# A change to a kernel

A Trainium2 kernel in raw Bass. Each change is traced through the code before it is run; then its result is given, and at the end why.

## The inputs

From the reference program:

~~~python
kernel_name = 'mk_flamingo_gated_d2_seqx_r4_41f237'
~~~

The reference program's inputs, by name, type and shape:

~~~text
x: float32 [2, 1024, 256]
ctx_1024: float32 [2, 77, 256]
fside_BxSxS2_0: float32 [2, 1024, 77]
g_xattn: float32 [2]
g_ffn: float32 [2]
L0_xattn_w_q: float32 [256, 256]
L0_xattn_w_k: float32 [256, 256]
L0_xattn_w_v: float32 [256, 256]
L0_xattn_w_o: float32 [256, 256]
L0_ffn_w1: float32 [1024, 256]
L0_ffn_w2: float32 [256, 1024]
L1_xattn_Wq: float32 [256, 256]
L1_xattn_bq: float32 [256]
L1_xattn_Wk: float32 [256, 256]
L1_xattn_bk: float32 [256]
L1_xattn_Wv: float32 [256, 256]
L1_xattn_bv: float32 [256]
L1_xattn_Wo: float32 [256, 256]
L1_xattn_bo: float32 [256]
L1_xattn_distance_scaling: float32 []
L1_ffn_router_w: float32 [8, 256]
L1_ffn_router_b: float32 [8]
L1_ffn_w1: float32 [8, 256, 1024]
L1_ffn_b1: float32 [8, 1024]
L1_ffn_w2: float32 [8, 1024, 256]
L1_ffn_b2: float32 [8, 256]
L1_ffn_gamma: float32 [256]
L1_ffn_beta: float32 [256]
~~~

## The kernel

This version passes the check below. Parts that the changes do not touch are left out, as marked.

~~~python
import numpy as np
from contextlib import ExitStack
import concourse.bass as bass
from concourse import mybir
F32, F16 = mybir.dt.float32, mybir.dt.float16
ALU = mybir.AluOpType
ACT = mybir.ActivationFunctionType
AX = mybir.AxisListType
B, S, D, H, KEYS, HID = 2, 1024, 256, 16, 77, 1024
HD = D // H
N = B * S
NT = N // 128
UR = 256
NU = N // UR
UPB = NU // B
DK = D // 128
FK = HID // 128
HH = H // 2
TPH = 5
KR = -(-HH * KEYS // TPH)
KC = KR * TPH
VW = HD + 1
VH0 = [t * KR // KEYS for t in range(TPH)]
VHN = [min(HH, ((t + 1) * KR - 1) // KEYS + 1) - VH0[t] for t in range(TPH)]
SLOTS = max(VHN)
GH = 4
QB = 2 * HD
QM = 3 * QB
# ... lines 29 to 35 stand in the diff
SK = 16.0
SSC = SY * SK / HD ** -0.5
SM = 1024.0
SV = 64.0
# ... lines 40 to 45 left out
def build(nc, io):
    es = ExitStack()
    with es:
        def sb(name, shape, dt=F32):
            return es.enter_context(nc.sbuf_tensor(name, shape, dt))
        def sem(name):
            return es.enter_context(nc.semaphore(name))
        id32 = sb("id32", [128, 128])
# ... lines 54 to 56 left out
        hmask = sb("hmask", [128, HH], F16)
        selb = sb("selb", [128, KC], F16)
        sel = selb[0:KEYS, :]
        pmask = sb("pmask", [128, 2])
# ... lines 61 to 63 left out
        wraw = {}
        wspace = sb("wspace", [128, 2, 4, DK, D])
        space = sb("space", [128, 4 * HID])
        for l in (0, 1):
            for w in "qkvo":
                wraw[l, w] = wspace[:, l, "kvqo".index(w), :, :]
        whl = {}
        for w in "qo":
            whl[1, w] = [sb(f"w{w}1_{p}", [128, DK, D], F16) for p in ("hi", "lo")]
        tw_raw = sb("tw_raw", [128, 2, DK * HID])
        tw1_raw = tw_raw[:, 0, :].rearrange("p (c n) -> p c n", c=DK)
        tw2_raw = tw_raw[:, 1, :].rearrange("p (c n) -> p c n", c=FK)
        ew1_raw = space[:, 0:2 * HID].rearrange("p (c n) -> p c n", c=DK)
        ew2_raw = space[:, 2 * HID:].rearrange("p (c n) -> p c n", c=FK)
# ... lines 78 to 83 stand in the diff
        orow = sb("orow", [128, 2, D])
        NSC = 5
        bc = sb("bc", [128, NSC + 2 * D])
# ... lines 87 to 93 left out
        bN = sb("bN", [128, NT, KEYS], F16)
        bb = sb("bb", [128, N], F16)
        bT = [bb[0:KEYS, :], sb("bT_lo", [KEYS, N], F16)]
        k32 = sb("k32", [128, DK, B * KEYS])
        ksp = [sb(f"ksp_{p}", [128, DK, B * KEYS], F16) for p in ("hi", "lo")]
# ... lines 99 to 107 stand in the diff
        xTf = sb("xTf", [128, NU, DK, UR])
        xTs = xTf[:, :, :, :].rearrange("p u c r -> p (u c r)").bitcast(F16).rearrange(
            "p (u a c r) -> p u a c r", u=NU, a=2, c=DK)
        q = [sb(f"q_{p}", [128, 2, DK, UR], F16) for p in ("hi", "lo")]
        mx = sb("mx", [128, 2, H + 128]);
        mT = sb("mT", [H, 2, UR], F16)
        p32b = sb("p32", [128, 4 * 2 * UR])
        p32 = p32b[0:KR, :].rearrange("p (n t r) -> p n t r", n=4, t=2)
        pp = [sb(f"pp_{p}", [128, 2 * 2 * TPH * UR], F16) for p in ("hi", "lo")]
# ... lines 117 to 128 left out
        hqT = wspace[:, 1].rearrange("p a b c -> p (a b c)").bitcast(F16).rearrange("p (a j c r) -> p a j c r", a=2, j=2, c=FK)
        eh32 = h32[:, :, :].rearrange("p a (b c r) -> p (a b) c r", b=2, c=2)
        ehT = [t[:, 0:2 * FK * UR].rearrange("p (a c r) -> p a c r", a=2, c=FK) for t in pp]
        y32, xgb = [hq1[:, i, :].rearrange("p (a j d) -> p a j d", a=2, j=2) for i in (0, 1)]
        def psum(name, banks):
            return es.enter_context(nc.psum_tensor(name, [128, banks, 512], F32))
        psD2, psBE, psA = psum("psD", 2), psum("psBE", 2), psum("psA", 4)
# ... lines 136 to 141 stand in the diff
            return (psD2, psBE)[n % 2][:, :, :].rearrange("p b c -> p (b c)")
        def hTps(j):
            return psA[:, j, :][:, :].bitcast(F16)[:, 0:FK * 128].rearrange("p (c r) -> p c r", c=FK)
        def lnb(u):
            return {1: psG, 3: psA[:, 1, :], 5: psA[:, 1, :]}.get(u, psX)
        def itb(l, u):
            return psX if l == 0 and u >= NU - 4 else psQ
        def acc_(u):
            return psA[:, 2 - u % 2, :]
        def eps_(n):
            return (psD2[:, 0, :], psD2[:, 1, :], psBE[:, 0, :], psBE[:, 1, :])[n % 4]
        d_x = [sem(f"d_x{u}") for u in range(NU)]
        d_ctx = sem("d_ctx"); d_row = sem("d_row"); d_col = sem("d_col")
        d_w = {k: sem(f"d_w{k[1]}{k[0]}") for k in wraw}
        d_tw1 = sem("d_tw1"); d_tw2 = sem("d_tw2"); d_ew1 = sem("d_ew1"); d_ew2 = sem("d_ew2")
        d_dist = sem("d_dist")
        d_out = [sem(f"d_out{i}") for i in (0, 1)]
# ... lines 159 to 168 stand in the diff
        n_dve, n_pool = [0], [0]
        s_var = sem("s_var"); s_rs = sem("s_rs")
        class Stage:
            def __init__(self, tag, names):
                self.s = {n: sem(f"{n}_{tag}") for n in names.split()}
            def __getitem__(self, n):
                return self.s[n]
        A = [Stage(f"a{l}", "pq pm pmT psc ppv poT pwo pxT qhi qlo mx mTc exp phi plo norm oTh oTl res fac app xn dq q1 xTh xTl")
             for l in (0, 1)]
# ... lines 178 to 184 stand in the diff
        def parts(u):
            return [xTs[:, u, i, :, :] for i in (0, 1)]
        block = es.enter_context(nc.Block())
        @block.sync
        def _(sp):
            def load_x(u):
                sp.dma_start(xs[:, 2 * u:2 * u + 2, :],
                             io["x"][u * UR:(u + 1) * UR, :].rearrange("(t p) d -> p t d", p=128)).then_inc(d_x[u], 16)
# ... lines 193 to 218 stand in the diff
                if l == 1 and u == 0:
                    sp.wait_ge(A[0]["psc"], 5 * NU)
                ge(sp, a["psc"], 5 * (u - NQ + 1))
                for p in (0, 2):
# ... lines 223 to 229 stand in the diff
            def shift_rows(l, u):
# ... lines 231 to 238 stand in the diff
            load_x(1)
            load_w(0, "qvo")
            for u in (2, 3):
                load_x(u)
            sp.dma_start(distN[:, :, :], io["distN"].rearrange("(t p) k -> p t k", p=128)).then_inc(d_dist, 16)
            sp.dma_start(distT[:, :], io["distT"]).then_inc(d_dist, 16)
# ... lines 245 to 257 stand in the diff
            sp.dma_start(tw2_raw[:, :, :], io["tw2"].rearrange("(c p) n -> p c n", p=128)).then_inc(d_tw2, 16)
            query_blocks(0, 1)
            shift_rows(0, 1)
            query_blocks(0, 2)
            load_w(1, "kv")
            shift_rows(0, 2)
            query_blocks(0, 3)
            load_w(1, "qo")
            shift_rows(0, 3)
            for u in range(4, NU):
                query_blocks(0, u)
# ... lines 269 to 275 stand in the diff
            sp.dma_start(ew2_raw[:, :, :], io["ew2"][0].rearrange("(c p) n -> p c n", p=128)).then_inc(d_ew2, 16)
            for u in range(NU):
                query_blocks(1, u)
                shift_rows(1, u)
            for u in range(NU):
                sp.wait_ge(E["out"], u + 1)
                sp.dma_start(io["out"][u * UR:(u + 1) * UR, :].rearrange("(t p) d -> p t d", p=128),
                             y32[:, u % 2, :, :]).then_inc(d_out[u % 2], 16)
            for i in (0, 1):
                sp.wait_ge(d_out[i], 16 * NU // 2)
        @block.gpsimd
        def _(pool):
            def link(i):
                n_pool[0] += 1
                i.then_inc(c_pool, 1)
                pool.wait_ge(c_pool, n_pool[0])
            def diag(t, v):
# ... lines 293 to 306 stand in the diff
            def factors(n, scale):
                rsqrt(n)
                g = lns[:, n % 4, :, :]
                pool.wait_ge(s_rs, n + 1)
                link(nc.gpsimd.tensor_tensor(g[:, 2, :], g[:, 1, :], g[:, 1, :], ALU.mult))
                link(nc.gpsimd.tensor_tensor(g[:, 3, :], g[:, 0, :], g[:, 2, :], ALU.mult))
                link(nc.gpsimd.tensor_scalar(g[:, 4, :], g[:, 3, :], -0.5 * scale, 1.5 * scale, ALU.mult, ALU.add))
                link(nc.gpsimd.tensor_tensor(g[:, 5, :], g[:, 4, :], g[:, 1, :], ALU.mult))
# ... lines 315 to 327 left out
            def normalise(n, out, u, scale):
                g = factors(n, scale)
                link(nc.gpsimd.tensor_tensor(out, xs[:, 2 * u:2 * u + 2, :],
                                             mv[:, n % 4, :, 0:1].to_broadcast([128, 2, D]), ALU.subtract))
                return nc.gpsimd.tensor_tensor(out, out, g[:, 5, :].unsqueeze(2).to_broadcast([128, 2, D]), ALU.mult)
            nc.gpsimd.memset(epsc[:, 1:2], 1e-9)
            nc.gpsimd.memset(epsc[:, 3:4], MAGIC)
            nc.gpsimd.memset(epsc[:, 4:5], MAGICQ)
# ... lines 336 to 355 stand in the diff
                                            base=-QL, pattern=[[0, 2], [-1, KEYS - BLO]], channel_multiplier=1)
            i.then_inc(s_const, 1)
            link(nc.gpsimd.memset(selb[:, :], 0.0))
            selv = selb[:, 0:HH * KEYS].rearrange("p (h k) -> p h k", h=HH)
            link(nc.gpsimd.affine_select(out=selv, in_=selv, compare_op=ALU.not_equal, fill=SM, base=0,
                                         pattern=[[0, HH], [-1, KEYS]], channel_multiplier=1))
            nc.gpsimd.affine_select(out=selv[:, :, 0:BLO], in_=selv[:, :, 0:BLO], compare_op=ALU.not_equal, fill=SM,
                                    base=-KEYS, pattern=[[0, HH], [-1, BLO]], channel_multiplier=1)
# ... lines 364 to 370 stand in the diff
            for t in range(TPH):
                v = vm[:, t, :]
                at = KR * t - KEYS * VH0[t]
                link(nc.gpsimd.affine_select(out=v, in_=v, compare_op=ALU.is_ge, fill=0.0, base=at,
                                             pattern=[[-KEYS, SLOTS]], channel_multiplier=1))
                i = nc.gpsimd.affine_select(out=v, in_=v, compare_op=ALU.is_ge, fill=0.0, base=KEYS - 1 - at,
                                            pattern=[[KEYS, SLOTS]], channel_multiplier=-1)
                if t < TPH - 1:
                    link(i)
            i.then_inc(s_const, 1)
            diag(id16, 1.0)
            def plo(l, u, r):
# ... lines 383 to 388 left out
                nc.gpsimd.tensor_tensor(pl[:, u % 2, 2 * r:2 * r + 2, :], p32[:, n % 4, :, :],
                                        ph[:, u % 2, 2 * r:2 * r + 2, :], ALU.subtract).then_inc(a["plo"], 1)
# ... lines 391 to 402 left out
                if s == 3:
                    diag(idm, SM)
            pool.wait_ge(s_gsc, 3)
# ... lines 406 to 414 stand in the diff
                                        orow[:, 0:1, :].to_broadcast([128, 2, D]), ALU.add).then_inc(F["xb"], 1)
            pool.wait_ge(s_tw, 8)
            for s in range(NU + 4):
                attn_slot(1, s)
            for u in range(NU):
# ... lines 420 to 425 left out
                nc.gpsimd.tensor_tensor(xnk[:, 2 * u:2 * u + 2, :], xnk[:, 2 * u:2 * u + 2, :],
                                        orow[:, 1:2, :].to_broadcast([128, 2, D]), ALU.add).then_inc(E["xb"], 1)
                factors_dve(4 * NU + u, E["fac"])
        @block.scalar
        def _(act):
# ... lines 431 to 437 stand in the diff
                        i = a_(k32[:, c, :], src, ACT.Copy, scale=SK)
                    else:
                        i = a_(k32[:, c, :], src, ACT.Identity, scale=SK, bias=bks[:, c:c + 1])
                i.then_inc(s_k32, 1)
            def tables_v(l):
                act.wait_ge(s_vp, l + 1)
                ge(act, s_v, l)
                a_(v32[:, :, :], psA[0:KEYS, 1 - l, :].rearrange("p (b d) -> p b d", b=B), ACT.Copy,
                   scale=SV).then_inc(s_v32, 1)
            def xT_hi(stage, u, bank=psX):
                act.wait_ge(stage["pxT"], u + 1)
                a_(xTs[:, u, 0, :, :], bank[:, :].rearrange("p (c r) -> p c r", c=DK), ACT.Copy).then_inc(stage["xTh"], 1)
            def ln0_transposed(u):
                act.wait_ge(L0["pxT"], u + 1)
                a_(xTf[:, u, :, :].rearrange("p c r -> p (c r)"), (psG if u == 1 else lnb(u))[:, :],
# ... lines 453 to 478 stand in the diff
                for j in (0, 1):
# ... lines 480 to 486 stand in the diff
                if (s, r) in ((1, 4), (2, 4), (3, 1)):
                    ln0_transposed(2 * s + 1)
# ... lines 489 to 492 left out
                if s == 1 and r in (0, 2):
                    act.wait_ge(d_dist, 32)
                    t, b_ = ((distN, epsc[:, 1:2]), (distT, epsc[0:KEYS, 1:2]))[r // 2]
                    a_(t, t, ACT.Ln, bias=b_).then_inc(s_ln, 1)
                if s == 2 and r == 5:
                    act.wait_ge(d_row, 16 * 7)
                    a_(gate[:, :], bc[:, 0:4], ACT.Tanh).then_inc(s_gate, 1)
                if s in (2, 3) and r == 5:
                    k = s - 2
                    raw, w, d = ((tw1_raw, tw1, d_tw1), (tw2_raw, tw2, d_tw2))[k]
                    act.wait_ge(d, 16)
                    a_(w[:, :, :], raw[:, :, :], ACT.Abs, accum_out=wsum[:, k:k + 1]).then_inc(s_abs, 1)
                t = slice(r // 3 * NT // 2, (r // 3 + 1) * NT // 2)
                c = slice(r // 3 * N // 2, (r // 3 + 1) * N // 2)
                if s == 5 and r in (1, 4):
                    act.wait_ge(s_ln, 2)
                    act.wait_ge(s_gsc, 3)
                    a_(bN[:, t, :], distN[:, t, :], ACT.Copy, scale=dcol[:, 0:1])
                if s == 6 and r in (1, 4):
# ... lines 512 to 517 stand in the diff
                    act.wait_ge(d, 16)
                    act.wait_ge(F["pm1"], 2 * NU) if s == 3 else act.wait_ge(F["pm2"], NU)
                n = w[0].shape[1] // 2
                i = r // 3
                a_(w[0][:, i * n:(i + 1) * n, :], raw[:, i * n:(i + 1) * n, :], ACT.Copy, scale=SW).then_inc(s_sph, 1)
# ... lines 523 to 532 left out
            def outputs_hi(l, u):
# ... lines 534 to 536 left out
                a_((oTf[:, u % 2, :, :], oTs[:, u % 2, 0, :, :])[l], psX[:, :].rearrange("p (c r) -> p c r", c=DK),
                   ACT.Copy).then_inc(a["oTh"], 1)
# ... lines 539 to 560 left out
            def shifts(l, u):
# ... lines 562 to 564 left out
                a_(mT[:, u % 2, :], psBE[0:H, 0, 0:UR], ACT.Identity, scale=1.0 / SM,
                   bias=epsc[0:H, 6:7]).then_inc(a["mTc"], 1)
            def exponent(l, u, r):
                a, n = A[l], 5 * u + r
                if 0 <= u < NU:
                    act.wait_ge(a["psc"], n + 1)
                    ge(act, a["plo"], n - 3)
                    a_(p32[:, n % 4, :, :], psD[n % 2][0:KR, :].rearrange("p (t r) -> p t r", t=2),
                       ACT.Exp, scale=1.0 / SSC).then_inc(a["exp"], 1)
            def high(l, u, r):
                a, n = A[l], 5 * u + r
                if 0 <= u < NU:
                    act.wait_ge(a["exp"], n + 1)
                    ge(act, a["ppv"], 2 * (u - 1))
                    a_(ph[:, u % 2, 2 * r:2 * r + 2, :], p32[:, n % 4, :, :], ACT.Copy).then_inc(a["phi"], 1)
# ... lines 580 to 619 left out
            def ternary_hidden(u):
# ... lines 621 to 623 left out
                if u < NU:
                    for j in (0, 1):
# ... lines 626 to 631 left out
                        a_(h32[:, j, :], hps(n), ACT.Gelu, scale=dq1[:, n:n + 1]).then_inc(f["gelu"], 1)
            def ternary_transposed(u):
                f = F
                if 0 <= u < NU:
                    for j in (0, 1):
                        act.wait_ge(f["phT"], 2 * u + j + 1)
                        ge(act, f["pm2"], u - 1)
                        a_(hqT[:, u % 2, j, :, :], hTps(j), ACT.Identity, bias=epsc[:, 5:6]).then_inc(f["hTc"], 1)
# ... lines 640 to 658 left out
            def expert_hidden(u, steps=range(4)):
                e = E
                if u == 0:
                    act.wait_ge(s_spl, 6)
                act.wait_ge(A[1]["ppv"], min(2 * (NU - 1 + u), 2 * NU))
                ge(act, e["pm2"], u - 1)
                for r in steps:
# ... lines 666 to 668 left out
                    for i2 in (0, 1):
                        c = 2 * r + i2
                        i = a_(ehT[0][:, u % 2, c, :], eps_(n)[:, i2 * UR:(i2 + 1) * UR], ACT.Relu,
                               scale=1.0 / SW, bias=b1s[:, c:c + 1])
                        i = a_(eh32[:, n % 4, i2, :], eps_(n)[:, i2 * UR:(i2 + 1) * UR], ACT.Relu,
# ... lines 674 to 682 stand in the diff
                    ln0_transposed(2 * s + 2)
                if s == 2:
# ... lines 685 to 707 left out
        def _(dve):
            v = nc.vector
            def link(i):
                n_dve[0] += 1
                i.then_inc(c_dve, 1)
                dve.wait_ge(c_dve, n_dve[0])
# ... lines 714 to 729 left out
            def apply(n, out, src, r):
                for j in (0, 1):
                    i = v.tensor_scalar(out[:, j, :], src[:, j, :], mv[:, n % 4, j, 0:1], r[:, j:j + 1],
                                        ALU.subtract, ALU.mult)
                return i
            def xT_lo(stage, u, bank=psX):
                dve.wait_ge(stage["xTh"], u + 1)
                v.tensor_tensor(xTs[:, u, 1, :, :], bank[:, :].rearrange("p (c r) -> p c r", c=DK),
# ... lines 738 to 746 stand in the diff
                    dve.wait_ge(A[0]["pm"], 6 * NU)
                v.tensor_tensor(kt[:, c, b, 0:HH * KEYS].rearrange("p (h k) -> p h k", h=HH),
                                ksp[0][:, c:c + 1, b * KEYS:(b + 1) * KEYS].to_broadcast([128, HH, KEYS]),
                                hmask[:, :].unsqueeze(2).to_broadcast([128, HH, KEYS]), ALU.mult).then_inc(s_kt, 1)
            def tables_v(l, step):
                if step == 0:
                    dve.wait_ge(s_v32, l + 1)
                    ge(dve, s_vop, 4 * l)
                    link(v.tensor_copy(vsp[0][:, :, 0:D], v32[:, :, :]))
                    v.tensor_tensor(vsp[1][:, :, 0:D], v32[:, :, :], vsp[0][:, :, 0:D], ALU.subtract).then_inc(s_v, 1)
                    return
                b, hf = divmod(step - 1, 2)
                dve.wait_ge(s_vop, 4 * l + step)
                for p in (0, 1):
                    src = (psG, psX)[l][0:KR, p * 240:(p + 1) * 240].rearrange("p (t s d) -> p t s d", t=TPH, s=SLOTS)
                    i = v.tensor_tensor((vo, vlo)[p][:, b, hf, :, :, 0:HD], src,
                                        vm[:, :, :].unsqueeze(3).to_broadcast([KR, TPH, SLOTS, HD]), ALU.mult)
                i.then_inc(s_vo, 1)
                v.tensor_scalar(vo[:, b, hf, :, :, HD], vm[:, :, :], SM * SONE, None, ALU.mult).then_inc(s_vo, 1)
# ... lines 766 to 768 left out
            def ln0_apply(u, r):
                ge(dve, L0["pxT"], u - 1)
# ... lines 771 to 793 stand in the diff
                if (s, r) == (0, 1):
                    queries_lo(0, 0)
                if (s, r) == (0, 4):
                    key_rows()
            def small_columns(r):
                if r == 0:
                    dve.wait_ge(s_gate, 1)
                    dve.wait_ge(d_row, 16 * 7)
                    dve.wait_ge(d_col, 16 * 4)
# ... lines 803 to 821 left out
            def ternary_round(k, i):
                raw, w = [t[:, :, :].rearrange("p c n -> p (c n)")[:, i * 512:(i + 1) * 512]
# ... lines 824 to 826 left out
                v.scalar_tensor_tensor(w, raw, wrs[:, 0, k:k + 1], w, ALU.is_gt, ALU.subtract).then_inc(s_tw, 1)
            def bias_low(i):
                c = slice(i * N // 2, (i + 1) * N // 2)
                dve.wait_ge(s_bt, i + 1)
                v.scalar_tensor_tensor(bT[1][:, c], distT[:, c], dcol[0:KEYS, 0:1], bT[0][:, c], ALU.mult,
                                       ALU.subtract).then_inc(s_bias, 1)
            def expert_weights_low(k, i):
                raw, w = ((ew1_raw, ew1), (ew2_raw, ew2))[k]
                c = slice(i * w[0].shape[1] // 2, (i + 1) * w[0].shape[1] // 2)
                dve.wait_ge(s_sph, 2 + 2 * k + i + 1)
                v.scalar_tensor_tensor(w[1][:, c, :], raw[:, c, :], SW, w[0][:, c, :], ALU.mult,
                                       ALU.subtract).then_inc(s_spl, 1)
# ... lines 839 to 880 left out
            def divide(l, u):
# ... lines 882 to 886 left out
                v.tensor_tensor(o32[:, u % 2, :, :].rearrange("p j (h d) -> p j h d", h=H), banks[:, :, :, 0:HD],
                                rec[:, :, :].unsqueeze(3).to_broadcast([128, 2, H, HD]), ALU.mult).then_inc(a["norm"], 1)
            def attn_slot(l, s, ln):
                a = A[l]
                for r in range(6):
                    j, k = divmod(r, 3)
                    if s < NU:
                        n = 6 * s + r
                        hn = (6, 6, 4)[k]
# ... lines 896 to 903 stand in the diff
                    if r == (1 if s < NU else 0) and 0 <= s - 4 < NU:
                        residual_stats(l, s - 4, ln)
# ... lines 906 to 910 left out
                    if r == 3 and l == 1 and 0 <= u < NU:
                        dve.wait_ge(a["oTh"], u + 1)
                        v.tensor_tensor(oTs[:, u % 2, 1, :, :], psX[:, :].rearrange("p (c r) -> p c r", c=DK),
                                        oTs[:, u % 2, 0, :, :], ALU.subtract).then_inc(a["oTl"], 1)
# ... lines 915 to 922 left out
                    if l == 0 and s == 1 and 1 <= r < 5:
                        if r == 1:
                            dve.wait_ge(s_const, C_VM)
# ... lines 926 to 972 left out
            def expert_hidden(u, steps=range(4)):
                e = E
                dve.wait_ge(A[1]["ppv"], min(2 * (NU - 1 + u), 2 * NU))
                for r in steps:
# ... lines 977 to 979 left out
                    v.tensor_tensor(ehT[1][:, u % 2, 2 * r:2 * r + 2, :], eh32[:, n % 4, :, :],
                                    ehT[0][:, u % 2, 2 * r:2 * r + 2, :], ALU.subtract).then_inc(e["hlo"], 1)
# ... lines 982 to 1044 left out
            for u in (NU - 2, NU - 1):
                expert_sum(u)
                expert_norm(u)
# ... lines 1048 to 1053 stand in the diff
                        i = tr(bank[:, c * UR + j * 128:c * UR + j * 128 + 128], src[:, j, c * 128:(c + 1) * 128], id32[:, :])
# ... lines 1055 to 1067 stand in the diff
                pe.wait_ge(d_w[l, "v"], 16)
                if l == 1:
                    pe.wait_ge(d_col, 16 * 4)
                    pe.wait_ge(A[0]["xTh"], NU - 4)
                    pe.wait_ge(s_k32, 2)
                for b in range(B):
# ... lines 1074 to 1079 left out
                i.then_inc(s_vp, 1)
            def tables_vo(l, k):
                b, hf = divmod(k, 2)
                if k == 0:
                    pe.wait_ge(s_v, l + 1)
                else:
                    pe.wait_ge(s_vo, 8 * l + 2 * k - 1)
# ... lines 1087 to 1094 left out
                i.then_inc(s_vop, 1)
            def ln0_transposes(u):
# ... lines 1097 to 1099 left out
                if u == 3:
                    pe.wait_ge(s_v32, 1)
                x_transposes(xn[:, u % 2, :, :], L0["pxT"], lnb(u))
            tables_k(0)
            pe.wait_ge(s_const, C_ID)
            ln0_transposes(0)
            ln0_transposes(1)
            def scores(l, u, r):
# ... lines 1108 to 1110 left out
                if r == 0:
                    pe.wait_ge(d_q[u % NQ], QN[l] * (u // NQ + 1) + l * QN[0] * len(range(u % NQ, NU, NQ)))
                    if u == 0:
# ... lines 1114 to 1120 stand in the diff
                rows = QL if l == 0 else QL + KEYS - BLO
                for k in (0, 1):
                    hf, t = divmod(2 * r + k, TPH)
                    o = psD[n % 2][0:KR, k * UR:(k + 1) * UR]
                    first = k == 0
                    if l == 1:
# ... lines 1127 to 1133 stand in the diff
            def maxima(l, u, r):
                a, b = A[l], u // UPB
                j, k = divmod(r, 3)
                n = 6 * u + r
                if r == 0:
                    pe.wait_ge(a["qhi"], u + 1)
                    if u == 0:
                        pe.wait_ge(s_kt, 4 * l + 2)
                    if u == UPB:
                        pe.wait_ge(s_kt, 4 * l + 4)
                ge(pe, a["mx"], n - 1)
                if r == 0:
                    ge(pe, a["mTc"], u)
                hn = (6, 6, 4)[k]
                first = True
                if l == 1:
# ... lines 1150 to 1158 stand in the diff
                a, b = A[l], u // UPB
                if not 0 <= u < NU:
                    return
                if j == 0:
                    if u == 0:
                        pe.wait_ge(s_vo, 8 * l + 8)
# ... lines 1165 to 1170 left out
                for hf in (0, 1):
                    for t in range(TPH):
                        h0, hn = hf * HH + VH0[t], VHN[t]
# ... lines 1174 to 1183 left out
            def project(l, u):
# ... lines 1185 to 1188 left out
                for j in (0, 1):
                    o = psX[:, j * D:(j + 1) * D]
                    rows_ = slice(j * 128, (j + 1) * 128)
                    first = j == 0
                    for c in range(DK):
                        if l == 0:
                            i = mm(o, oTf[:, u % 2, c, rows_], wraw[0, "o"][:, c, :], start=first,
                                   stop=(j == 1 and c == DK - 1))
                            first = False
                            continue
                        for x_, w_ in ((0, 0), (0, 1), (1, 0)):
                            i = mm(o, oTs[:, u % 2, x_, c, rows_], whl[1, "o"][w_][:, c, :], start=first,
                                   stop=(j == 1 and c == DK - 1 and x_ == 1))
                            first = False
                i.then_inc(a["pwo"], 1)
            def queries(l, u):
# ... lines 1205 to 1210 left out
                if l == 1:
                    ge(pe, a["xTl"], u - 5)
                xh, xl = parts(u)
# ... lines 1214 to 1220 stand in the diff
                        for x_, w_ in ((xh, 0), (xl, 0), (xh, 1)):
                            i = mm(psQ[:, c * UR:(c + 1) * UR], w[w_][:, k, c * 128:(c + 1) * 128], x_[:, k, :],
                                   start=(c == 0 and k == 0 and x_ is xh and w_ == 0), stop=(c == k == DK - 1 and w_ == 1))
                i.then_inc(a["pq"], 1)
            def input_transposed(l, u):
# ... lines 1226 to 1234 left out
                if l == 0 and u == NU - 5:
                    pe.wait_ge(s_k32, 2)
# ... lines 1237 to 1265 left out
            def shifts_transposed(l, u):
                a = A[l]
                pe.wait_ge(a["mx"], 6 * (u + 1))
# ... lines 1269 to 1272 left out
            def attn_slot(l, s):
                a = A[l]
                for r in range(6):
# ... lines 1276 to 1300 left out
                    if l == 0 and s == 4 and r == 0:
# ... lines 1302 to 1304 left out
                        mm(psQ[:, 0:2], ones32[:, :], wsum[:, :], start=True, stop=True).then_inc(s_wsp, 1)
                    if r == 4 and 0 <= s - 3 < NU:
                        if s == 3 and l == 0:
                            pe.wait_ge(d_w[0, "o"], 16)
# ... lines 1309 to 1316 left out
                    ln0_transposes(2 * s + 2)
            def before(l, u):
# ... lines 1319 to 1325 stand in the diff
                    if l == 1:
                        pe.wait_ge(s_const, C_IDM)
                        pe.wait_ge(s_bias, 2)
# ... lines 1329 to 1346 left out
            def ternary_transposed(u):
                f = F
                if u == 0:
                    pe.wait_ge(s_v32, 2)
# ... lines 1351 to 1364 left out
            def ternary_second(s):
# ... lines 1366 to 1378 left out
                if 0 <= u < NU:
                    pe.wait_ge(f["xn"], u + 1)
                    if u < 4:
                        pe.wait_ge(s_vo, 8 + 2 * u + 1)
# ... lines 1383 to 1388 left out
            def expert_hidden(u, steps=range(4)):
                e = E
                if u == 0:
                    pe.wait_ge(s_spl, 6)
# ... lines 1393 to 1456 left out
def kernel(**inputs):
# ... lines 1458 to 1478 left out
    io = {k: nc.dram_tensor(f"in_{k}", v.shape, mybir.dt.from_np(v.dtype), kind="ExternalInput").ap()
          for k, v in arrays.items()}
    io["out"] = nc.dram_tensor("out_0", (N, D), F32, kind="ExternalOutput").ap()
# ... lines 1482 to 1484 left out
~~~

## The check

Each version is built for the chip and then run in the instruction-level simulator with its race detector on. The run must end, and the outputs must be finite and agree with the reference within bounds. A version can fail by a data race, a semaphore race, a deadlock, NaN or inf, wrong values, a read of memory that it has not written, or a refusal by the build. The simulator fills memory that was never written with NaN and refuses most reads of bytes that still belong to an earlier tile.

## Change 1, to the kernel above

~~~diff
--- before.py
+++ after.py
@@ -29,7 +29,10 @@
 QL = QM + 2
 BLO = 128 - KEYS
 NQ = 3
-QN = (16 * (3 * GH + 2), 16 * (3 * GH + 3))
+QN = (16 * 5, 16 * 6)
+KW = 2 * KR
+KS = 2 * KEYS - KR
+MP = ((0, 5, 2), (5, 8, 1), (1, 4, 2))
 SX = 16.0
 SW = 16.0
 SY = SX * SW
@@ -78,6 +81,7 @@
         ew1 = [sb(f"ew1_{p}", [128, DK, HID], F16) for p in ("hi", "lo")]
         ew2 = [sb(f"ew2_{p}", [128, FK, D], F16) for p in ("hi", "lo")]
         tw1, tw2 = ew1[0], ew2[0]
+        wqp, wkp = [ew1[1][:, i, :].bitcast(F32).rearrange("p (k n) -> p k n", k=DK) for i in (0, 1)]
         bq_c = sb("bq_c", [128, DK]); bk_c = sb("bk_c", [128, DK]); b1_c = sb("b1_c", [128, FK])
         bqs = sb("bqs", [128, DK]); bks = sb("bks", [128, DK]); b1s = sb("b1s", [128, FK])
         bv_r = sb("bv_r", [1, D])
@@ -99,9 +103,10 @@
         v32 = sb("v32", [KEYS, B, D])
         vsp = [sb(f"vsp_{p}", [KEYS, B, D + HD], F16) for p in ("hi", "lo")]
         kt = sb("kt_hi", [128, DK, B, KC], F16)
-        kml = sb("km_lo", [128, DK, B, 2 * KEYS], F16)
-        ktb = sb("ktb", [128, DK * B, GH, 2 * KR], F16)
-        qb = sb("qb", [128, NQ, DK, GH, UR], F16)
+        km = sb("km", [128, 2, DK * B, KW], F16)
+        ktb = sb("ktb", [128, GH, DK * B, KW], F16)
+        ktbf = ktb[:, :, :, :].rearrange("p g n w -> p (g n w)")
+        qb = sb("qb", [128, NQ, GH, DK, UR], F16)
         vo = sb("vo", [KR, B, 2, TPH, SLOTS, VW], F16)
         vlo = sb("vlo", [KR, B, 2, TPH, SLOTS, HD], F16)
         wsum = sb("wsum", [128, 2]); ws = sb("ws", [128, 2]); wrs = sb("wrs", [128, 2, 2])
@@ -136,6 +141,10 @@
         psD = [psD2[:, i, :] for i in range(2)]
         psQ, psV, psX = psA[:, 0, :], psA[:, 1:3, :], psA[:, 3, :]
         psG = psA[:, 2, :]
+        def spread(w):
+            return w[:, :, :].rearrange("p k (c g r) -> p (k c) r g", c=DK, g=GH)
+        def spreaded(w):
+            return w[:, :, :].rearrange("p k (c r g) -> p (k c) r g", c=DK, g=GH)
         def low16(t):
             return t.bitcast(F16).rearrange("p (n two) -> p n two", two=2)[:, :, 0]
         def hps(n):
@@ -159,10 +168,10 @@
         s_const = sem("s_const")
         s_gate = sem("s_gate"); s_gsc = sem("s_gsc")
         s_abs = sem("s_abs"); s_wsp = sem("s_wsp"); s_ws = sem("s_ws"); s_tw = sem("s_tw");
-        s_spl = sem("s_spl")
+        s_spl = sem("s_spl"); s_wkp = sem("s_wkp"); s_wqp = sem("s_wqp")
         s_sph = sem("s_sph")
-        s_kp = sem("s_kp"); s_ks = sem("s_ks"); s_k32 = sem("s_k32"); s_v32 = sem("s_v32"); s_vp = sem("s_vp"); s_v = sem("s_v")
-        s_vop = sem("s_vop"); s_vo = sem("s_vo"); s_kt = sem("s_kt"); s_ktl = sem("s_ktl")
+        s_kp = sem("s_kp"); s_km = sem("s_km"); s_k32 = sem("s_k32"); s_v32 = sem("s_v32"); s_vp = sem("s_vp"); s_v = sem("s_v")
+        s_vop = sem("s_vop"); s_vo = sem("s_vo"); s_kt = sem("s_kt")
         d_ktb = sem("d_ktb"); d_bb = sem("d_bb"); d_q = [sem(f"d_q{i}") for i in range(NQ)]
         s_ln = sem("s_ln"); s_bt = sem("s_bt"); s_bm = sem("s_bm"); s_bias = sem("s_bias")
         c_dve = sem("c_dve"); c_pool = sem("c_pool")
@@ -178,7 +187,7 @@
         F = Stage("f0", "pm1 phT pm2 pxT gelu amax q1 hTc res xn xb xTh xTl")
         E = Stage("f1", "pm1 pm2 relu hlo y fac xgb xb out")
         L0 = Stage("l0", "fac xn pxT xT")
-        C_ONES, C_ID, C_HMASK, C_KTB, C_SEL, C_VM, C_ID16, C_IDM = range(1, 9)
+        C_ONES, C_ID, C_KTB, C_SEL, C_VM, C_ID16, C_IDM = range(1, 8)
         def ge(eng, s, n):
             if n > 0:
                 eng.wait_ge(s, n)
@@ -193,26 +202,16 @@
             def load_w(l, ws_):
                 for w in ws_:
                     sp.dma_start(wraw[l, w][:, :, :], io[f"w{w}{l}"].rearrange("(c p) n -> p c n", p=128)).then_inc(d_w[l, w], 16)
-            def key_blocks():
-                sp.wait_ge(A[0]["psc"], 5 * NU)
-                sp.wait_ge(s_kt, 8)
-                for g in range(GH):
-                    rows = slice(g * QB, (g + 1) * QB)
-                    cols = slice(g * 2 * KEYS, (g + 1) * 2 * KEYS)
-                    at = slice(g * (2 * KEYS - KR), g * (2 * KEYS - KR) + 2 * KEYS)
-                    for p in (0, 1):
-                        sp.dma_start(ktb[p * QB:(p + 1) * QB, :, g, at],
-                                     kt[rows, :, :, cols].rearrange("p c b k -> p (c b) k")).then_inc(d_ktb, 16)
-                sp.wait_ge(s_ktl, 2)
-                for g in range(GH):
-                    rows = slice(g * QB, (g + 1) * QB)
-                    at = slice(g * (2 * KEYS - KR), g * (2 * KEYS - KR) + 2 * KEYS)
-                    sp.dma_start(ktb[2 * QB:QM, :, g, at],
-                                 kml[rows, :, :, :].rearrange("p c b k -> p (c b) k")).then_inc(d_ktb, 16)
+            def key_blocks(l):
+                sp.wait_ge(s_km, l + 1)
+                if l == 0:
+                    sp.wait_ge(s_bm, 1)
+                else:
+                    sp.wait_ge(A[0]["psc"], 5 * NU)
+                for p, t in ((0, 0), (1, 0), (2, 1)):
+                    sp.dma_start(ktb[p * QB:(p + 1) * QB, :, :, :], km[:, t, :, :]).then_inc(d_ktb, 16)
             def head_pairs(l, u, p, t):
-                for g in range(GH):
-                    sp.dma_start(qb[p * QB:(p + 1) * QB, u % NQ, :, g, :],
-                                 t[g * QB:(g + 1) * QB, u % 2, :, :]).then_inc(d_q[u % NQ], 16)
+                sp.dma_start(qb[p * QB:(p + 1) * QB, u % NQ, :, :, :], t[:, u % 2, :, :]).then_inc(d_q[u % NQ], 16)
             def query_blocks(l, u):
                 a, i = A[l], u % NQ
                 sp.wait_ge(a["qhi"], u + 1)
@@ -223,7 +222,7 @@
                     head_pairs(l, u, p, q[0])
                 if l == 1:
                     v = bT[1][BLO:KEYS, u * UR:(u + 1) * UR]
-                    sp.dma_start(qb[QL:QL + KEYS - BLO, i, :, :, :].rearrange("p c g r -> p (c g) r"),
+                    sp.dma_start(qb[QL:QL + KEYS - BLO, i, :, :, :].rearrange("p g c r -> p (g c) r"),
                                  v.unsqueeze(1).to_broadcast([KEYS - BLO, GH * DK, UR])).then_inc(d_q[i], 16)
                 sp.wait_ge(a["qlo"], u + 1)
                 head_pairs(l, u, 1, q[1])
@@ -231,8 +230,8 @@
                 a, i = A[l], u % NQ
                 sp.wait_ge(a["mTc"], u + 1)
                 for r in (0, 1):
-                    sp.dma_start(qb[QM + r:QM + r + 1, i, :, :, :].rearrange("p c g r -> p (c g) r"),
-                                 mT[r:H:2, u % 2, :]).then_inc(d_q[i], 16)
+                    sp.dma_start(qb[QM + r:QM + r + 1, i, :, :, :].rearrange("p g c r -> p (g c) r"),
+                                 mT[r * HH:(r + 1) * HH, u % 2, :]).then_inc(d_q[i], 16)
             sp.dma_start(ctxT[:, :, :], io["ctxT"].rearrange("(c p) k -> p c k", p=128)).then_inc(d_ctx, 16)
             load_x(0)
             load_w(0, "k")
@@ -245,13 +244,16 @@
             for u in (4, 5):
                 load_x(u)
             sp.dma_start(tw1_raw[:, :, :], io["tw1"].rearrange("(c p) n -> p c n", p=128)).then_inc(d_tw1, 16)
+            key_blocks(0)
             for o, name in ((bc[:, 0:2], "g_xattn"), (bc[:, 2:4], "g_ffn"), (bc[:, 4:5], "dscale"),
                             (bc[:, NSC:NSC + D], "gamma"), (bc[:, NSC + D:], "beta"), (orow[:, 0, :], "bo"),
                             (orow[:, 1, :], "b2")):
                 sp.dma_start(o, io[name].to_broadcast([128, o.shape[1]])).then_inc(d_row, 16)
-            for o, name in ((bq_c, "bq"), (bk_c, "bk"), (b1_c, "b1"), (bv_r, "bv")):
+            query_blocks(0, 0)
+            for o, name in ((bq_c, "bq"), (bk_c, "bk")):
+                sp.dma_start(o[:, :], io[name].rearrange("(g r) c -> r g c", g=GH)).then_inc(d_col, 16)
+            for o, name in ((b1_c, "b1"), (bv_r, "bv")):
                 sp.dma_start(o[:, :], io[name]).then_inc(d_col, 16)
-            query_blocks(0, 0)
             shift_rows(0, 0)
             for u in (6, 7):
                 load_x(u)
@@ -269,7 +271,7 @@
                 shift_rows(0, u)
             sp.wait_ge(s_bias, 2)
             sp.dma_start(bb[KEYS:128, :], bT[1][0:BLO, :]).then_inc(d_bb, 16)
-            key_blocks()
+            key_blocks(1)
             sp.wait_ge(F["phT"], 2 * NU)
             sp.wait_ge(F["amax"], NU)
             sp.dma_start(ew1_raw[:, :, :], io["ew1"][0].rearrange("(c p) n -> p c n", p=128)).then_inc(d_ew1, 16)
@@ -293,14 +295,6 @@
                 link(nc.gpsimd.memset(t[:, :], 0.0))
                 nc.gpsimd.affine_select(out=t[:, :], in_=t[:, :], compare_op=ALU.not_equal, fill=v, base=0,
                                         pattern=[[-1, 128]], channel_multiplier=1).then_inc(s_const, 1)
-            def keys_low(l):
-                pool.wait_ge(s_ks, l + 1)
-                ge(pool, d_ktb, 12 * 16 * l)
-                for r in (0, 1):
-                    i = nc.gpsimd.tensor_scalar(
-                        kml[:, :, :, r * KEYS:(r + 1) * KEYS].rearrange("p c b k -> p (c b) k"),
-                        ksp[1][:, :, :].rearrange("p c (b k) -> p (c b) k", b=B), pmask[:, r:r + 1], None, ALU.mult)
-                i.then_inc(s_ktl, 1)
             def rsqrt(n):
                 pool.wait_ge(s_var, n + 1)
                 nc.gpsimd.tensor_tensor(lns[:, n % 4, 1, :], lns[:, n % 4, 0, :], mhalf[:, :], ALU.pow).then_inc(s_rs, 1)
@@ -336,20 +330,15 @@
             nc.gpsimd.memset(epsc[:, 5:6], -Q0)
             nc.gpsimd.memset(epsc[:, 6:7], -SHIFT * SSC / SM)
             nc.gpsimd.memset(mx[:, :, :], 0.0)
+            nc.gpsimd.memset(km[:, :, :, :].rearrange("p a n w -> p (a n w)").bitcast(F32), 0.0)
             link(nc.gpsimd.memset(mhalf[:, :], -0.5))
             nc.gpsimd.memset(ones32[:, :], 1.0).then_inc(s_const, 1)
             diag(id32, 1.0)
-            link(nc.gpsimd.memset(hmask[:, :], 1.0))
-            link(nc.gpsimd.affine_select(out=hmask[:, :], in_=hmask[:, :], compare_op=ALU.is_ge, fill=0.0, base=0,
-                                         pattern=[[-HD, HH]], channel_multiplier=1))
-            nc.gpsimd.affine_select(out=hmask[:, :], in_=hmask[:, :], compare_op=ALU.is_ge, fill=0.0, base=HD - 1,
-                                    pattern=[[HD, HH]], channel_multiplier=-1).then_inc(s_const, 1)
             rsqrt(0)
             rsqrt(1)
             pool.wait_ge(s_bm, 1)
             for g in range(GH):
-                at = g * (2 * KEYS - KR)
-                v = ktb[:, 0, g, at:at + 2 * KEYS].rearrange("p (h k) -> p h k", h=2)
+                v = ktb[:, g, 0, 0:2 * KEYS].rearrange("p (h k) -> p h k", h=2)
                 link(nc.gpsimd.affine_select(out=v, in_=v, compare_op=ALU.not_equal, fill=-SM, base=-QM,
                                              pattern=[[-1, 2], [0, KEYS]], channel_multiplier=1))
                 i = nc.gpsimd.affine_select(out=v[:, :, BLO:], in_=v[:, :, BLO:], compare_op=ALU.not_equal, fill=SM,
@@ -364,7 +353,6 @@
             nc.gpsimd.memset(kt[:, :, :, HH * KEYS:KC], 0.0)
             nc.gpsimd.memset(vsp[0][:, :, D:D + HD], 0.0)
             nc.gpsimd.memset(vsp[1][:, :, D:D + HD], 0.0).then_inc(s_const, 1)
-            keys_low(0)
             for u in (2, 3):
                 factors_act(u, SX, L0["fac"])
             link(nc.gpsimd.memset(vm[:, :, :], 1.0 / SM))
@@ -406,9 +394,6 @@
             for u in range(NU):
                 if u == 0:
                     pool.wait_ge(A[0]["pxT"], NU)
-                if u == 3:
-                    pool.wait_ge(A[0]["psc"], 5 * NU)
-                    keys_low(1)
                 ge(pool, F["pxT"], u - 1)
                 normalise(2 * NU + u, xn[:, u % 2, :, :], u, SX).then_inc(F["xn"], 1)
                 nc.gpsimd.tensor_tensor(xs[:, 2 * u:2 * u + 2, :], xs[:, 2 * u:2 * u + 2, :],
@@ -431,7 +416,7 @@
             a_ = nc.scalar.activation
             def tables_k(l):
                 act.wait_ge(s_kp, l + 1)
-                ge(act, s_ks, l)
+                ge(act, s_km, l)
                 for c in range(DK):
                     src = psQ[:, c * 256:c * 256 + B * KEYS]
                     if l == 0:
@@ -453,26 +438,17 @@
                    ACT.Copy).then_inc(L0["xT"], 1)
             act.wait_ge(s_const, C_ONES)
             a_(epsc[:, 0:1], epsc[:, 1:2], ACT.Copy)
-            def key_blocks():
-                act.wait_ge(s_const, C_KTB)
-                act.wait_ge(s_kt, 4)
-                for g in range(GH):
-                    rows = slice(g * QB, (g + 1) * QB)
-                    cols = slice(g * 2 * KEYS, (g + 1) * 2 * KEYS)
-                    at = slice(g * (2 * KEYS - KR), g * (2 * KEYS - KR) + 2 * KEYS)
-                    for p in (0, 1):
-                        act.dma_start(ktb[p * QB:(p + 1) * QB, :, g, at],
-                                      kt[rows, :, :, cols].rearrange("p c b k -> p (c b) k")).then_inc(d_ktb, 16)
-            def key_blocks_low():
-                act.wait_ge(s_ktl, 1)
-                for g in range(GH):
-                    rows = slice(g * QB, (g + 1) * QB)
-                    at = slice(g * (2 * KEYS - KR), g * (2 * KEYS - KR) + 2 * KEYS)
-                    act.dma_start(ktb[2 * QB:QM, :, g, at],
-                                  kml[rows, :, :, :].rearrange("p c b k -> p (c b) k")).then_inc(d_ktb, 16)
             def weights_hi(l, w):
                 act.wait_ge(d_w[l, w], 16)
-                a_(whl[l, w][0][:, :, :], wraw[l, w][:, :, :], ACT.Copy, scale=SW).then_inc(s_sph, 1)
+                hi, raw = whl[l, w][0], wraw[l, w]
+                if w == "q":
+                    a_(spreaded(hi), spread(raw), ACT.Copy, scale=SW).then_inc(s_sph, 1)
+                else:
+                    a_(hi[:, :, :], raw[:, :, :], ACT.Copy, scale=SW).then_inc(s_sph, 1)
+            def keys_spread(l):
+                act.wait_ge(d_w[l, "k"], 16)
+                ge(act, s_kp, l)
+                a_(spreaded(wkp), spread(wraw[l, "k"]), ACT.Copy).then_inc(s_wkp, 1)
             def ln0_applied(u):
                 act.wait_ge(L0["fac"], u - 1)
                 ge(act, L0["pxT"], u - 1)
@@ -480,7 +456,10 @@
                     i = a_(xn[:, u % 2, j, :], xs[:, 2 * u + j, :], ACT.Identity, scale=lns[:, u % 4, 5, j:j + 1],
                            bias=lns[:, u % 4, 7, j:j + 1])
                 i.then_inc(L0["xn"], 1)
+            keys_spread(0)
             tables_k(0)
+            act.wait_ge(d_w[0, "q"], 16)
+            a_(spreaded(wqp), spread(wraw[0, "q"]), ACT.Copy).then_inc(s_wqp, 1)
             ln0_transposed(0)
             ln0_transposed(1)
             def setup(s, r):
@@ -512,6 +491,8 @@
                     a_(bT[0][:, c], distT[:, c], ACT.Copy, scale=dcol[0:KEYS, 0:1]).then_inc(s_bt, 1)
                 if s in (4, 5) and r == 3:
                     weights_hi(1, "qo"[s - 4])
+                if s == 6 and r == 3:
+                    keys_spread(1)
             def expert_weights(s, r):
                 raw, w, d = ((ew1_raw, ew1, d_ew1), (ew2_raw, ew2, d_ew2))[s - 3]
                 if r == 1:
@@ -674,9 +655,7 @@
                                scale=1.0 / SW, bias=b1s[:, c:c + 1])
                     i.then_inc(e["relu"], 1)
             queries_hi(0, 0)
-            key_blocks()
             tables_v(0)
-            key_blocks_low()
             for s in range(NU + 1):
                 attn_slot(0, s)
                 if s < 3:
@@ -738,9 +717,15 @@
                                 xTs[:, u, 0, :, :], ALU.subtract).then_inc(stage["xTl"], 1)
             def split_keys(l):
                 dve.wait_ge(s_k32, l + 1)
-                ge(dve, s_ktl, l)
                 link(v.tensor_copy(ksp[0][:, :, :], k32[:, :, :]))
-                v.tensor_tensor(ksp[1][:, :, :], k32[:, :, :], ksp[0][:, :, :], ALU.subtract).then_inc(s_ks, 1)
+                link(v.tensor_tensor(ksp[1][:, :, :], k32[:, :, :], ksp[0][:, :, :], ALU.subtract))
+                ge(dve, d_ktb, 3 * 16 * l)
+                for p in (0, 1):
+                    for r in (0, 1):
+                        i = v.tensor_scalar(km[:, p, :, r * KEYS:(r + 1) * KEYS],
+                                            ksp[p][:, :, :].rearrange("p c (b k) -> p (c b) k", b=B), pmask[:, r:r + 1],
+                                            None, ALU.mult)
+                i.then_inc(s_km, 1)
             def keys_high(l, i):
                 b, c = divmod(i, DK)
                 if l == 1 and i == 0:
@@ -771,23 +756,26 @@
                 apply(u, xn[:, u % 2, :, :], xs[:, 2 * u:2 * u + 2, :], r).then_inc(L0["xn"], 1)
             def split_low(k, raw, hl):
                 dve.wait_ge(s_sph, k)
-                v.scalar_tensor_tensor(hl[1][:, :, :], raw[:, :, :], SW, hl[0][:, :, :],
-                                       ALU.mult, ALU.subtract).then_inc(s_spl, 1)
+                if k == 1:
+                    lo, raw, hi = spreaded(hl[1]), spread(raw), spreaded(hl[0])
+                else:
+                    lo, raw, hi = hl[1][:, :, :], raw[:, :, :], hl[0][:, :, :]
+                v.scalar_tensor_tensor(lo, raw, SW, hi, ALU.mult, ALU.subtract).then_inc(s_spl, 1)
             v.memset(ktb[:, :, :, :].rearrange("p n g k -> p (n g k)").bitcast(F32), 0.0).then_inc(s_bm, 1)
             ln0_stats(0)
             ln0_stats(1)
             ln0_apply(0, refine(0, SX))
-            dve.wait_ge(s_const, C_HMASK)
-            v.tensor_reduce(pmask[:, :], hmask[:, :].rearrange("p (g r) -> p r g", r=2), AX.X, ALU.max)
+            dve.wait_ge(s_const, C_ID)
+            link(v.tensor_reduce(hmask[:, :].rearrange("p (g e) -> p g e", e=2),
+                                 id32[:, :].rearrange("p (e r g) -> p g e r", e=2, g=GH), AX.X, ALU.max))
+            link(v.tensor_reduce(pmask[:, :], hmask[:, :].rearrange("p (g r) -> p r g", r=2), AX.X, ALU.max))
             split_keys(0)
             ln0_apply(1, refine(1, SX))
             for i in range(4):
                 keys_high(0, i)
             def key_rows():
                 dve.wait_ge(s_const, C_KTB)
-                v.tensor_copy(ktb[QM:, 1:, :, :].rearrange("p n g k -> p n (g k)"),
-                              ktb[QM:, 0:1, :, :].rearrange("p n g k -> p n (g k)").to_broadcast(
-                                  [128 - QM, DK * B - 1, GH * 2 * KR])).then_inc(s_bm, 1)
+                v.tensor_copy(ktb[QM:, :, 1:, :], ktb[QM:, :, 0:1, :].to_broadcast([128 - QM, GH, DK * B - 1, KW])).then_inc(s_bm, 1)
             def ln0_steps(s, r):
                 if (s, r) in ((0, 2), (0, 3), (0, 5), (1, 1), (1, 5), (2, 1)):
                     ln0_stats({(0, 2): 2, (0, 3): 3, (0, 5): 4, (1, 1): 5, (1, 5): 6, (2, 1): 7}[s, r])
@@ -896,8 +884,9 @@
                         dve.wait_ge(a["pm"], n + 1)
                         if r == 0:
                             ge(dve, a["pmT"], s - 1)
-                        v.tensor_reduce(mx[:, s % 2, j * H + 6 * k:j * H + 6 * k + hn],
-                                        psBE[:, n % 2, 0:hn * KEYS].rearrange("p (h k) -> p h k", h=hn),
+                        pairs = mx[:, s % 2, j * H:(j + 1) * H].rearrange("p (e q) -> p q e", e=2)
+                        v.tensor_reduce(pairs[:, MP[k][0]:MP[k][1]:MP[k][2], :],
+                                        psBE[:, n % 2, 0:hn * KEYS].rearrange("p (q e k) -> p q e k", e=2, k=KEYS),
                                         AX.X, ALU.max).then_inc(a["mx"], 1)
                     if r == 0 and 0 <= s - 3 < NU:
                         divide(l, s - 3)
@@ -1048,6 +1037,8 @@
         @block.tensor
         def _(pe):
             mm, tr = nc.tensor.matmul, nc.tensor.transpose
+            def block(g, n, t):
+                return (g * DK * B + n) * KW - g * KS + (t - g) * KR
             def x_transposes(src, done, bank=psX):
                 for j in (0, 1):
                     for c in range(DK):
@@ -1055,13 +1046,13 @@
                 i.then_inc(done, 1)
             def tables_k(l):
                 pe.wait_ge(d_ctx, 16)
-                pe.wait_ge(d_w[l, "k"], 16)
+                pe.wait_ge(s_wkp, l + 1)
                 if l == 1:
                     pe.wait_ge(A[0]["qlo"], NU)
                     pe.wait_ge(A[0]["xTh"], NU - 5)
                 for c in range(DK):
                     for k in range(DK):
-                        i = mm(psQ[:, c * 256:c * 256 + B * KEYS], wraw[l, "k"][:, k, c * 128:(c + 1) * 128],
+                        i = mm(psQ[:, c * 256:c * 256 + B * KEYS], wkp[:, k, c * 128:(c + 1) * 128],
                                ctxT[:, k, :], start=(c == 0 and k == 0), stop=(c == k == DK - 1))
                 i.then_inc(s_kp, 1)
             def tables_v(l):
@@ -1114,7 +1105,7 @@
                         if l == 1:
                             pe.wait_ge(F["gelu"], 2 * NU)
                             pe.wait_ge(d_bb, 16)
-                        pe.wait_ge(d_ktb, 12 * 16 * (l + 1))
+                        pe.wait_ge(d_ktb, 3 * 16 * (l + 1))
                         pe.wait_ge(s_bm, 2)
                 n = 5 * u + r
                 ge(pe, a["exp"], n - 1)
@@ -1127,7 +1118,7 @@
                         mm(o, selb[:, t * KR:(t + 1) * KR], bb[:, u * UR:(u + 1) * UR], start=first, stop=False)
                         first = False
                     for g in range(max(t - 1, 0), min(t + 1, GH)):
-                        i = mm(o, ktb[0:rows, hf * B + b, g, (t - g) * KR:(t - g + 1) * KR], qb[0:rows, u % NQ, hf, g, :],
+                        i = mm(o, ktbf[0:rows, block(g, hf * B + b, t):block(g, hf * B + b, t) + KR], qb[0:rows, u % NQ, g, hf, :],
                                start=first, stop=(k == 1 and g == min(t + 1, GH) - 1))
                         first = False
                 i.then_inc(a["psc"], 1)
@@ -1150,9 +1141,9 @@
                     mm(psBE[:, n % 2, 0:hn * KEYS], idm[:, :],
                        bN[:, 2 * u + j:2 * u + j + 1, :].to_broadcast([128, hn, KEYS]), start=True, stop=False)
                     first = False
-                for hf, c0, c1, o0 in (((0, 0, 6, 0),), ((0, 6, 8, 0), (1, 0, 4, 2)), ((1, 4, 8, 0),))[k]:
+                for hf, c0, c1, o0 in (((0, 0, 6, 0),), ((1, 4, 6, 0), (0, 6, 8, 2), (1, 6, 8, 4)), ((1, 0, 4, 0),))[k]:
                     i = mm(psBE[:, n % 2, o0 * KEYS:(o0 + c1 - c0) * KEYS], q[0][:, u % 2, hf, j * 128:(j + 1) * 128],
-                           kt[:, hf, b, c0 * KEYS:c1 * KEYS], start=first, stop=(k != 1 or hf == 1))
+                           kt[:, hf, b, c0 * KEYS:c1 * KEYS], start=first, stop=(k != 1 or c0 + hf == 7))
                     first = False
                 i.then_inc(a["pm"], 1)
             def values(l, u, j):
@@ -1214,7 +1205,7 @@
                 for c in range(DK):
                     for k in range(DK):
                         if l == 0:
-                            i = mm(psQ[:, c * UR:(c + 1) * UR], wraw[0, "q"][:, k, c * 128:(c + 1) * 128], xTf[:, u, k, :],
+                            i = mm(psQ[:, c * UR:(c + 1) * UR], wqp[:, k, c * 128:(c + 1) * 128], xTf[:, u, k, :],
                                    start=(c == 0 and k == 0), stop=(c == k == DK - 1))
                             continue
                         w = whl[1, "q"]
@@ -1319,7 +1310,7 @@
                 pe.wait_ge((L0["xT"], F["xTl"])[l], u + 1)
                 if u == 0:
                     if l == 0:
-                        pe.wait_ge(d_w[0, "q"], 16)
+                        pe.wait_ge(s_wqp, 1)
                         pe.wait_ge(s_k32, 1)
                     if l == 1:
                         pe.wait_ge(s_spl, 2)
~~~

### Trace

Step 1, the hunks in order.
- Constants: QN becomes (80, 96); KW = 248, KS = 30 and MP are new.
- wqp and wkp are fp32 views of ew1[1].
- kml goes, km [128,2,4,248] comes; ktb becomes [128,4,4,248] with flat view ktbf; qb becomes (g, c).
- spread and spreaded are the source and destination views of a column permutation.
- Semaphores s_wkp, s_wqp and s_km come; s_ks and s_ktl go. C_HMASK goes, so C_KTB is 3.
- SP: key_blocks(l) uses three DMAs and head_pairs one; shift_rows reads contiguous mT halves; bq and bk are loaded permuted; key_blocks(0) and query_blocks(0,0) are placed earlier.
- Pool: keys_low and the hmask selects go, a km memset comes, and the ktb selects use the new index.
- ACT: its key_blocks and key_blocks_low go; weights_hi is permuted; keys_spread and the wqp copy come.
- DVE: split_keys writes km; hmask and pmask come from id32; key_rows and the maxima output are re-indexed.
- PE: block(), new score operands, new maxima order, new waits for wkp and wqp.

Step 2, the permutation. Column c*128+g*32+r moves to c*128+r*4+g, so partition 4r+g carries pair g. `qb[p*QB:(p+1)*QB, u % NQ, :, :, :]` walks r, g, c, row; the source `t[:, u % 2, :, :]` walks 4r+g, c, row. The orders agree. km to ktb gives (r, g, n, w) on both sides. The bk load "(g r) c -> r g c" puts row g*32+r on partition 4r+g. The shapes differ while the element counts agree, for instance 32*4*2*256 = 128*2*256.

Step 3, the masks. Does hmask fit the new partitions? id32 column e*64+r*4+g is reduced over r into hmask (g e), so head 2g+e is 1 on partitions of pair g with r in that half. pmask then takes parity e. Both reduces are linked before split_keys reads pmask, and id32 is awaited through C_ID = 2. These hold.

Step 4, block(). For g=0, t=0, n=0 the offset is 0. For g=1, t=1, n=0 it is 992-30 = 962, thirty columns inside the zero tail (154..247) of g=0, n=3; pair 1 begins at key 154 and tile 1 at 124, so 30 is right. For g=3, t=3, n=2 it is 14*248-90 = 3382, still inside the previous block's tail, whose zeros start at 13*248+154 = 3378. For g=3, t=4, n=3 it is 3720-90+124 = 3754, ending at 3878 of 3968. No overrun, and the borrowed columns are zeros.

Step 5, maxima order. shift_rows sends row index 2g+c. For k=0, half 0 heads 0..5 are pairs 0,1,2, indices 0,2,4, and MP is (0,5,2). For k=1 the pieces are half 1 pair 2 (5), half 0 pair 3 (6), half 1 pair 3 (7), and MP is (5,8,1). For k=2, half 1 pairs 0,1 are indices 1,3, and MP is (1,4,2). Stop falls at c0+hf = 7, the third piece. Everything matches.

Step 6, counts. Per u: four head_pairs DMAs? The `for p in (0, 2)` loop gives two, the low part one, shift rows two: 5*16 = 80. Layer 1 adds the bias row DMA: 96. QN agrees. d_ktb is 3*16 per layer, as PE and split_keys expect.

Step 7, wkp and wqp. `keys_spread(1)` waits `ge(act, s_kp, l)`, so PE has finished reading the first wkp. The later write of ew1[1] by expert_weights_low waits on s_sph, whose ACT producer waits on F["pm1"] 2*NU, long after the PE reads. This closes.

Step 8, startup liveness. key_blocks(0) on SP needs s_km 1, which comes from k32, PE tables_k(0), s_wkp and d_w k, all loaded earlier. query_blocks(0,0) needs qhi and qlo; the q and v weights and x(0) are queued before it. bq and bk are awaited only by small_columns and layer 1 users. No cycle is visible.

Step 9, what replaced the removed ACT waits. The old ACT key_blocks had `act.wait_ge(s_const, C_KTB)` and s_kt. The new SP form for l == 0 has `sp.wait_ge(s_km, l + 1)` and `sp.wait_ge(s_bm, 1)`. s_bm 1 is only the DVE memset of ktb. Who else touches ktb? Pool, after its own `pool.wait_ge(s_bm, 1)`: `v = ktb[:, g, 0, 0:2 * KEYS]`, then affine_select with in_=v and out=v, twice per g. The slice covers all 128 partitions, rows 0..95 included. base=-QM alters values only from row 96, but the other rows are still read and written back.

Step 10, is there an indirect order? The DMA writes `ktb[p * QB:(p + 1) * QB, :, :, :]`, rows 0..31, 32..63 and 64..95, with n=0 columns 0..153 inside. The chain to s_km is: s_k32, C_ID, refine(0) using s_rs, then split_keys. C_ID is incremented before the ktb selects, and both rsqrt calls also precede them in Pool's stream. Nothing on this chain waits for C_KTB; DVE waits for it only in key_rows, at (0,4), after split_keys. SP's earlier printed instructions are loads without such a wait. Once s_bm is 1, Pool's eight selects and SP's three DMAs are therefore free against each other. Both sides write the same bytes.

Step 11, the harm. A select that reads a zero before the DMA lands and writes it after erases key values for n=0. PE waits s_bm 2 and d_ktb 48, which cover each party's completion but not their mutual order.

Step 12, the km memset. It sits in Pool's stream before the C_ID increment that DVE awaits, and its pad columns are read by the DMA only after s_km. It is less exposed than Step 9.

Step 13, weighing. Layout, counts and liveness hold on the printed lines. The unordered pair is Pool's affine_select on ktb rows 0..95 and SP's key_blocks(0) write. It lacks an ordering edge in every schedule and occurs near the start, before any wrong value could reach an output. The forecast is a data race.

Verdict before the run: it fails with a data race (chance of passing: 8 in 100).

### Result

The version was refused by the build.

~~~text
AssertionError: scalar_tensor_tensor: in0 lowers to [[4096, 128], [128, 4], [1, 32], [32, 4]], which has 3 free dimensions of more than one element; the compiler back end takes at most two besides the partition dimension (contiguous dimensions merge: slice or rearrange the operand so that they do, or issue one scalar_tensor_tensor per outer index) (the compiler back end: "ScalarTensorTensor instruction requires 2D or 3D inputs")
  line 995, in _: attn_slot(0, s, NU)
  line 918, in attn_slot: later_stages(l, s, r)
  line 842, in later_stages: split_low(1 + k, wraw[1, "qo"[k]], whl[1, "qo"[k]])
  line 763, in split_low: v.scalar_tensor_tensor(lo, raw, SW, hi, ALU.mult, ALU.subtract).then_inc(s_spl, 1)
~~~

## Why change 1 failed

Another version passed the same check. Against the failing version:

~~~diff
--- before.py
+++ after.py
@@ -205,7 +205,7 @@
             def key_blocks(l):
                 sp.wait_ge(s_km, l + 1)
                 if l == 0:
-                    sp.wait_ge(s_bm, 1)
+                    sp.wait_ge(s_const, C_KTB)
                 else:
                     sp.wait_ge(A[0]["psc"], 5 * NU)
                 for p, t in ((0, 0), (1, 0), (2, 1)):
@@ -757,10 +757,12 @@
             def split_low(k, raw, hl):
                 dve.wait_ge(s_sph, k)
                 if k == 1:
-                    lo, raw, hi = spreaded(hl[1]), spread(raw), spreaded(hl[0])
+                    for n in range(DK * DK):
+                        i = v.scalar_tensor_tensor(spreaded(hl[1])[:, n], spread(raw)[:, n], SW, spreaded(hl[0])[:, n],
+                                                   ALU.mult, ALU.subtract)
                 else:
-                    lo, raw, hi = hl[1][:, :, :], raw[:, :, :], hl[0][:, :, :]
-                v.scalar_tensor_tensor(lo, raw, SW, hi, ALU.mult, ALU.subtract).then_inc(s_spl, 1)
+                    i = v.scalar_tensor_tensor(hl[1][:, :, :], raw[:, :, :], SW, hl[0][:, :, :], ALU.mult, ALU.subtract)
+                i.then_inc(s_spl, 1)
             v.memset(ktb[:, :, :, :].rearrange("p n g k -> p (n g k)").bitcast(F32), 0.0).then_inc(s_bm, 1)
             ln0_stats(0)
             ln0_stats(1)
~~~

The build allows `scalar_tensor_tensor` at most two free dimensions of more than one element. That limit is stated by the message.

For `k == 1`, `split_low` now passes `spread(raw)`, the view `"p k (c g r) -> p (k c) r g"` with DK = 2 and GH = 4. `(k c)` merges to four blocks of step 128. Inside a block, `r` has 32 elements of step 1 and `g` has 4 of step 32. Since `r` stands outside `g`, that pair cannot merge, and 32 steps of 1 do not continue into the 128 step. Three free dimensions remain, exactly the printed `[128, 4], [1, 32], [32, 4]`. The partition step of 4096 is the row of `wspace`, 2·4·2·256. The `spreaded` views keep memory order and do merge, so the message names only in0.

The repair loops over `range(DK * DK)` and indexes `[:, n]`. This removes the `(k c)` dimension and leaves `r` and `g`, which is within the limit. The four instructions cover the four blocks, and `i.then_inc(s_spl, 1)` on the last keeps the count at one. This cures the operand. The ACT calls on the same `spread` views remain in the version that passed, so the limit belongs to this instruction.

On a chip. The build refuses this version, so no program exists and nothing reaches a chip.

The trace in hindsight. Step 1 never listed the `split_low` hunk. Step 2 settled the permutation by order and element counts, without lowering `spread(raw)` to steps for the instruction that takes it. Step 13 then said "Layout, counts and liveness hold on the printed lines". Writing the view out with D = 256 gives steps 128, 1 and 32, three free dimensions. The printed definition and the `scalar_tensor_tensor` call were enough for that count, though the limit of two is not in the Trainium skill.

Steps 9 to 11 found a second fault in the code: Pool's selects on `ktb` and the copies of `key_blocks(0)` are unordered under `sp.wait_ge(s_bm, 1)`. Not run, since the build stopped first. The passing version does not have it, because it waits `sp.wait_ge(s_const, C_KTB)`. Even if real, a race ranks behind a refusal at build, so Step 13 ranked it wrongly. Step 12 named the edges that order the `km` memset, C_ID before `split_keys` and `s_km` before the copies, but ended on "less exposed" instead of concluding that they close it; those lines are unchanged in the version that passed.

To carry over. When a change permutes an operand with a rearranged view, write out each operand's steps and counts after merging, for every instruction that takes the view, and compare the free dimensions with that instruction's own limit. For `scalar_tensor_tensor` it is two.
